# A change to a kernel

A Trainium2 kernel in Tile. Each change is traced through the code before it is run; then its result is given, and at the end why.

## The inputs

From the reference program:

~~~python
kernel_name = 'mk_seq_postln_d2_jaxref_r4_8a5948'
~~~

The reference program's inputs, by name, type and shape:

~~~text
L0_attn_x: float32 [4, 1024, 256]
L0_attn_Wq: float32 [256, 256]
L0_attn_Wk: float32 [256, 256]
L0_attn_Wv: float32 [256, 512]
L0_attn_Wg: float32 [256, 512]
L0_attn_Wgk1: float32 [256, 16]
L0_attn_Wgk2: float32 [16, 256]
L0_attn_bgk2: float32 [256]
L0_attn_Wo: float32 [512, 256]
L0_attn_rms_w: float32 [128]
L0_ffn_ln_gamma: float32 [256]
L0_ffn_ln_beta: float32 [256]
L0_ffn_router_w: float32 [8, 256]
L0_ffn_gate_up_w: float32 [8, 1536, 256]
L0_ffn_down_w: float32 [8, 256, 768]
L0_ffn_shared_gate_up_w: float32 [512, 256]
L0_ffn_shared_down_w: float32 [256, 256]
L1_attn_Wq: float32 [512, 256]
L1_attn_bq: float32 [512]
L1_attn_Wk: float32 [512, 256]
L1_attn_bk: float32 [512]
L1_attn_Wv: float32 [256, 256]
L1_attn_bv: float32 [256]
L1_attn_Wo: float32 [256, 256]
L1_attn_bo: float32 [256]
L1_attn_head_norm_w: float32 [16, 16]
L1_attn_lq1: float32 [16, 16]
L1_attn_lk1: float32 [16, 16]
L1_attn_lq2: float32 [16, 16]
L1_attn_lk2: float32 [16, 16]
L1_ffn_Wr: float32 [256, 8]
L1_ffn_Wi: float32 [8, 256, 256]
L1_ffn_Wo: float32 [8, 256, 256]
~~~

## The kernel

This version passes the check below. Parts that the changes do not touch are left out, as marked.

~~~python
from contextlib import ExitStack
from itertools import zip_longest
import numpy as np
import concourse.bass as bass
import concourse.tile as tile
from concourse import mybir
from concourse.bass import ts
from concourse.masks import make_causal_mask, make_identity
from concourse._compat import with_exitstack
F32 = mybir.dt.float32
AF = mybir.ActivationFunctionType
ALU = mybir.AluOpType
AX = mybir.AxisListType
PSUM = bass.MemoryType.PSUM
P = 128
D = 256
DC = D // P
S = 1024
NT = S // P
E = 8
GH, GV, CH = 4, 512, 64
# ... lines 22 to 24 left out
AH, HD = 16, 16
LAMBDA_INIT = 0.2
SL = 32
VW = HD + 1
class Ctx:
    def __init__(self, tc, const, xres):
        self.tc, self.nc = tc, tc.nc
        self.const, self.xres = const, xres
# ... lines 33 to 42 left out
def layernorm(c, pool, out, src, eps=1e-5):
    nc = c.nc
    st = pool.tile([P, 6], F32, tag="ln_st", name="ln_st")
# ... lines 46 to 50 left out
def bc(ap, axis, n):
    a = ap.unsqueeze(axis)
    shape = list(a.shape)
    shape[axis] = n
    return a.to_broadcast(shape)
def top2(c, pool, logits, n):
    nc = c.nc
    def new(shape, name):
        return pool.tile(shape, F32, tag=name, name=name)
# ... lines 60 to 70 left out
    def first(src, k):
# ... lines 72 to 75 left out
        rk = new([P, n, E], f"t_rk{k}")
# ... lines 77 to 87 left out
def layer0_attention(c, B, x, xT, wq, wk, wv, wg, wgk1, wgk2a, wo, rms_w, router):
    tc, nc, ident = c.tc, c.nc, c.ident
    NG = 4
    GT = NG * P
    with ExitStack() as es:
        wp = es.enter_context(tc.tile_pool(name="a0_w", bufs=1))
        io = es.enter_context(tc.tile_pool(name="a0_io", bufs=2))
        gp = es.enter_context(tc.tile_pool(name="a0_g", bufs=2))
        sp = es.enter_context(tc.tile_pool(name="a0_s", bufs=2))
        st = es.enter_context(tc.tile_pool(name="a0_st", bufs=4))
        ps = es.enter_context(tc.tile_pool(name="a0_ps", bufs=2, space=PSUM))
        ps1 = es.enter_context(tc.tile_pool(name="a0_ps1", bufs=1, space=PSUM))
# ... lines 100 to 109 left out
        wv_s = weight(wv, GV, "wv_s")
        wo_s = wp.tile([P, GH, D], F32)
# ... lines 112 to 148 left out
        for grp in range(B * S // GT):
# ... lines 150 to 189 left out
            for pr in range(2):
                bp = ps1.tile([P, NG, P], F32, tag="bp", name="bp")
# ... lines 192 to 207 left out
                rp = ps1.tile([P, 2, D], F32, tag="bp", name="rp")
# ... lines 209 to 217 left out
            for tt in range(NG):
                vp = ps.tile([P, GV], F32, tag="proj", name="vp")
                rows(vp, wv_s, 0, GV, tt)
                nc.scalar.copy(v[:, tt, :], vp)
            for tt in range(NG):
# ... lines 223 to 236 left out
                before = []
                for ch in range(2):
# ... lines 239 to 245 left out
                    last = tt * P + ch * CH + CH - 1
# ... lines 247 to 270 left out
                sq = sp.tile([P, GH, P], F32, bufs=1)
                nc.scalar.activation(sq, op.rearrange("p (h f) -> p h f", h=GH), AF.Square)
                ss = st.tile([P, GH], F32)
# ... lines 274 to 281 left out
                tp = ps1.tile([P, GH, P], F32, tag="tp", name="tp")
# ... lines 283 to 286 left out
                yp = ps1.tile([P, D], F32, tag="tp", name="yp")
# ... lines 288 to 293 left out
        for _ in ahead:
            pass
def transposed(c, ps, tag, src):
    tp = ps.tile([P, DC, P], F32, tag=tag, name="tp")
    for d in range(DC):
        c.nc.tensor.transpose(tp[:, d, :], src[:, ts(d, P)], c.ident)
    return tp
class Router:
    def __init__(self, c, es, B, gamma, beta, rwT, sguT, sdT):
        tc, nc = c.tc, c.nc
        T = B * S
        TT = T // P
        U32 = mybir.dt.uint32
        kp = es.enter_context(tc.tile_pool(name="r0_k", bufs=1))
        st = es.enter_context(tc.tile_pool(name="r0_st", bufs=4))
        self.es2 = ExitStack()
        wp = self.es2.enter_context(tc.tile_pool(name="r0_w", bufs=1, side="right"))
        sp = self.es2.enter_context(tc.tile_pool(name="r0_s", bufs=1, side="right"))
# ... lines 312 to 332 left out
        at = wp.tile([P, 2, TT], F32)
# ... lines 334 to 337 left out
        def shared(b, h, pg, pu, py):
# ... lines 339 to 349 left out
            for i in range(HB // P):
                acc = c.xres[b * NT + h * (HB // P) + i]
                yp = py[0].tile([P, D], F32, tag=py[1], name="yp")
# ... lines 353 to 355 left out
        def route(b, py, pg, pu):
            lg = sp.tile([P, NT, E], F32, tag="lgs", name="lgs")
            xns = []
            for i in range(NT):
                h, k = divmod(i, HB // P)
# ... lines 361 to 364 left out
                xns.append(xn)
                layernorm(c, st, xn, c.xres[b * NT + i])
                yield
                tp = transposed(c, py[0], py[1], xn)
                for d in range(DC):
                    nc.vector.tensor_scalar(
                        nT[:, d, ts(k, P)], tp[:, d, :], gb[:, 0, d : d + 1], gb[:, 1, d : d + 1],
                        ALU.mult, ALU.add,
                    )
                yield
                lp = py[0].tile([P, E], F32, tag=py[1], name="lg")
                mm(nc, lp, [(nT[:, d, ts(k, P)], rw[:, d, :]) for d in range(DC)])
                nc.scalar.copy(lg[:, i, :], lp)
                yield
                if k == HB // P - 1 and b < B - 2:
                    yield from shared(b, h, pg, pu, py)
            _, oh1, oh2, v1, v2 = top2(c, sp, lg, NT)
            yield
            bs = ts(b, NT)
            nc.vector.tensor_copy(ohs[:, 0, bs, :], oh1)
            nc.vector.tensor_copy(ohs[:, 1, bs, :], oh2)
            d2 = sp.tile([P, NT], F32)
            nc.vector.tensor_tensor(d2, v2, v1, ALU.subtract)
            nc.scalar.activation(d2, d2, AF.Exp)
            g1 = sp.tile([P, NT], F32)
            nc.vector.tensor_scalar(g1, d2, 1.0, None, ALU.add)
            nc.vector.reciprocal(gates[:, 0, bs], g1)
            nc.vector.tensor_tensor(gates[:, 1, bs], d2, gates[:, 0, bs], ALU.mult)
            oh = sp.tile([P, NT, E], F32)
            nc.vector.tensor_tensor(oh, oh1, oh2, ALU.add)
# ... lines 395 to 397 left out
            for i in range(b * NT, b * NT + NT):
                nc.vector.tensor_tensor(free[:, i + 1, :], nt[:, 1, i - b * NT, :], free[:, i, :], ALU.add)
            row = sp.tile([P, NT, E], F32)
            nc.vector.tensor_tensor(row, nt[:, 0], free[:, bs, :], ALU.add)
            for k, o in enumerate((oh1, oh2)):
                r = sp.tile([P, NT, E], F32, tag=f"r{k}", name=f"r{k}")
                nc.vector.tensor_tensor(r, row, o, ALU.mult)
                nc.vector.tensor_reduce(at[:, k, bs], r, AX.X, ALU.add)
            ri = sp.tile([P, 2, NT], U32)
            nc.vector.tensor_copy(ri, at[:, :, bs])
            for i in range(NT):
                for k in range(2):
                    s = nc.gpsimd.indirect_dma_start(
                        rows, bass.IndirectOffsetOnAxis(ap=ri[:, k, i : i + 1], axis=0), xns[i], None
                    )
                    for o in sent:
                        tc.declare_no_dep(s.ins, o.ins, reason="no two tokens have the same row")
                    sent.append(s)
                yield
        self.kp, self.st, self.gb = kp, st, gb
        self.ohs, self.gates, self.at, self.free, self.iEW = ohs, gates, at, free, iEW
        self.route, self.shared = route, shared
def layer0_ffn(c, es0, B, r, wpk):
    tc, nc = c.tc, c.nc
    T = B * S
    TT = T // P
    RB = 256
    NB = 2 * T // RB + E - 1
    NJ = RB // P
    U32 = mybir.dt.uint32
    W1 = DC * 2 * FF
    st0 = r.st
    yp0 = es0.enter_context(tc.tile_pool(name="f0_yt", bufs=3, reuse_waits="tile"))
    ohs, gates, at, free, iEW, gb, rows = r.ohs, r.gates, r.at, r.free, r.iEW, r.gb, r.rows
    with ExitStack() as es:
        wp = es.enter_context(tc.tile_pool(name="f0_w", bufs=1, reuse_waits="tile"))
        ep = es.enter_context(tc.tile_pool(name="f0_e", bufs=2, reuse_waits="tile"))
        sp = es.enter_context(tc.tile_pool(name="f0_s", bufs=3, reuse_waits="tile"))
        pt = es.enter_context(tc.tile_pool(name="f0_pt", bufs=2, space=PSUM, reuse_waits="tile"))
        pg = es.enter_context(tc.tile_pool(name="f0_pg", bufs=2, space=PSUM, reuse_waits="tile"))
        pu = es.enter_context(tc.tile_pool(name="f0_pu", bufs=2, space=PSUM, reuse_waits="tile"))
        py = es.enter_context(tc.tile_pool(name="f0_py", bufs=2, space=PSUM, reuse_waits="tile"))
        outs = tc.dram_tile([NB * RB, D], F32, name="f0_outs")
        def count(shape, pattern, base, mult):
            k = wp.tile(shape, F32, name=f"n{len(consts)}", tag=f"n{len(consts)}")
            nc.gpsimd.iota(k, pattern=pattern, base=base, channel_multiplier=mult, allow_small_or_imprecise_dtypes=True)
            consts.append(k)
# ... lines 445 to 452 left out
        rest = (
            step for b in range(B - 2, B) for h in range(2) for step in r.shared(b, h, ps[1], ps[2], ps[0])
        )
        for k, _ in enumerate(r.route(B - 1, *ps)):
            if k > 3 * NT and k % 2:
                next(rest, None)
# ... lines 459 to 462 left out
        first = wp.tile([P, E + 1], F32)
        nc.vector.memset(first, 0.0)
        nb = wp.tile([P, E], F32)
        nc.vector.tensor_reduce(nb, more, AX.X, ALU.add)
        for e in range(E):
            nc.vector.tensor_tensor(first[:, e + 1 : e + 2], first[:, e : e + 1], nb[:, e : e + 1], ALU.add)
        of = wp.tile([P, NB, E], F32)
        lt = wp.tile([P, NB, E], F32)
        nc.vector.tensor_tensor(of, bc(iNB, 2, E), bc(first[:, 0:E], 1, NB), ALU.is_ge)
        nc.vector.tensor_tensor(lt, bc(iNB, 2, E), bc(first[:, 1 : E + 1], 1, NB), ALU.is_lt)
        nc.vector.tensor_tensor(of, of, lt, ALU.mult)
        def pick(v, name):
            nc.vector.tensor_tensor(lt, of, bc(v, 1, NB), ALU.mult)
            r = wp.tile([P, NB], F32, tag=name, name=name)
            nc.vector.tensor_reduce(r, lt, AX.X, ALU.add)
# ... lines 478 to 480 left out
        nc.vector.tensor_scalar(ex, ex, float(P), iP, ALU.mult, ALU.add)
        nc.vector.tensor_copy(wi, ex)
        off = wp.tile([P, E], F32)
        nc.vector.scalar_tensor_tensor(off, first[:, 0:E], -float(RB), iEW, ALU.mult, ALU.add)
        end = wp.tile([P, E], F32)
        nc.vector.tensor_scalar(end, free[:, TT, :], -1.0, None, ALU.add)
        start = pick(off, "start")
        nc.vector.scalar_tensor_tensor(start, iNB, float(RB), start, ALU.mult, ALU.add)
        last = pick(end, "last")
        xf = wp.tile([P, NB, NJ], F32)
        nc.vector.tensor_tensor(xf, bc(start, 2, NJ), bc(iJ, 1, NB), ALU.add)
        nc.vector.tensor_tensor(xf, xf, bc(last, 2, NJ), ALU.min)
        xi = wp.tile([P, NB, NJ], U32)
        nc.vector.tensor_copy(xi, xf)
        for _ in rest:
            pass
# ... lines 497 to 500 left out
        nc.vector.tensor_reduce(less, of2, AX.X, ALU.add)
        nc.vector.tensor_tensor(less, at, less, ALU.subtract)
        yi = r.kp.tile([P, 2, TT], U32, name="yi", tag="yi")
        nc.vector.tensor_copy(yi, less)
        def rows_of(i):
            w = ep.tile([P, W1 + NF * D], F32, tag="w", name="w")
            nc.gpsimd.indirect_dma_start(w, None, wpk, bass.IndirectOffsetOnAxis(ap=wi[:, i : i + 1], axis=0))
            tp = pt.tile([P, DC, NJ, P], F32, tag="t", name="tx")
            for j in range(NJ):
                x = sp.tile([P, D], F32, tag="xg", name="xg", bufs=4)
                nc.gpsimd.indirect_dma_start(
                    x, None, rows, bass.IndirectOffsetOnAxis(ap=xi[:, i, j : j + 1], axis=0)
                )
                for d in range(DC):
                    nc.tensor.transpose(tp[:, d, j, :], x[:, ts(d, P)], c.ident)
            nT = sp.tile([P, DC, RB], F32, tag="nTb", name="nTb", bufs=2)
            for d in range(DC):
                nc.vector.tensor_scalar(
                    nT[:, d, :], tp[:, d].rearrange("p j q -> p (j q)"), gb[:, 0, d : d + 1],
                    gb[:, 1, d : d + 1], ALU.mult, ALU.add,
# ... lines 521 to 523 left out
        for i in range(NB):
            w1, w2, nT = ahead
            hT = sp.tile([P, NF, RB], F32, tag="hT", name="hT", bufs=2)
            for f in range(0, NF, 2):
                gps = pg.tile([P, 2, RB], F32, tag="g", name="gpb")
                ups = pu.tile([P, 2, RB], F32, tag="u", name="upb")
                for k in range(2):
                    mm(nc, gps[:, k, :], [(w1[:, d, ts(f + k, P)], nT[:, d, :]) for d in range(DC)])
                for k in range(2):
                    mm(nc, ups[:, k, :], [(w1[:, d, ts(NF + f + k, P)], nT[:, d, :]) for d in range(DC)])
                sg = sp.tile([P, 2, RB], F32, tag="sg", name="sgb")
                nc.scalar.activation(sg, gps, AF.Silu)
                nc.vector.tensor_tensor(hT[:, f : f + 2, :], ups, sg, ALU.mult)
            if i + 1 < NB:
                ahead = rows_of(i + 1)
            yp = py.tile([P, NJ, D], F32, tag="y", name="ypb")
            for j in range(NJ):
                mm(nc, yp[:, j, :], [(hT[:, f, ts(j, P)], w2[:, f, :]) for f in range(NF)])
# ... lines 542 to 571 stand in the diff
        nc.sync.dma_start(wv_s, wvT.rearrange("(c p) f -> p c f", p=P))
        wo_s = wp.tile([P, DC, D], F32)
        nc.sync.dma_start(wo_s, woT.rearrange("(c p) f -> p c f", p=P))
        hw = wp.tile([P, DC], F32)
        nc.sync.dma_start(hw, hnw.rearrange("(c p) -> p c", p=P), allow_slow_non_contiguous=True)
        for d in range(DC):
            nc.vector.tensor_scalar(
                wo_s[:, d, :], wo_s[:, d, :], hw[:, d : d + 1], 1.0 - LAMBDA_INIT, ALU.mult, ALU.mult
            )
        bqk_b = wp.tile([P, 2, 512], F32)
        nc.sync.dma_start(bqk_b, bqk.partition_broadcast(P))
        bv_b = wp.tile([P, D], F32)
        nc.sync.dma_start(bv_b, bv.partition_broadcast(P))
        bo_b = wp.tile([P, D], F32)
        nc.sync.dma_start(bo_b, bo.partition_broadcast(P))
        tr = wp.tile([P, NT, 2, 3, 8], F32)
        nc.sync.dma_start(tr, trig.rearrange("(t p) u k f -> p t u k f", p=P))
        lam = wp.tile([P, AH, 2], F32)
        nc.vector.memset(lam, 1.0)
        ls = wp.tile([P, 2, AH], F32)
        with tc.tile_pool(name="a1_l", bufs=1, reuse_waits="tile") as lpool:
            lq = lpool.tile([P, 4, AH, HD], F32)
            nc.sync.dma_start(lq, lqk.partition_broadcast(P))
            lp = lpool.tile([P, 2, AH, HD], F32)
            nc.vector.tensor_tensor(lp[:, 0], lq[:, 0], lq[:, 1], ALU.mult)
            nc.vector.tensor_tensor(lp[:, 1], lq[:, 2], lq[:, 3], ALU.mult)
            nc.vector.tensor_reduce(ls, lp, AX.X, ALU.add)
        nc.scalar.activation(ls, ls, AF.Exp)
        ld = wp.tile([P, AH], F32)
        nc.vector.tensor_tensor(ld, ls[:, 1, :], ls[:, 0, :], ALU.subtract)
        nc.vector.tensor_scalar(lam[:, :, 1], ld, LAMBDA_INIT, None, ALU.subtract)
        BF = mybir.dt.bfloat16
        maskneg = wp.tile([P, 4, P], BF)
        ident16 = wp.tile([P, P], BF)
        with tc.tile_pool(name="a1_k", bufs=1, reuse_waits="tile") as kp:
            mask32 = kp.tile([P, P], F32)
# ... lines 608 to 617 stand in the diff
            nc.gpsimd.memset(w, 0.0)
            nc.gpsimd.memset(w[:, 1, :, HD : HD + 1], 1.0)
            qks.append(w)
        for i in range(2):
            va = wp.tile([P, NT, UH * VW + SL - VW], F32, tag=f"va{i}", name=f"va{i}")
            nc.gpsimd.memset(va, 1.0)
            vas.append(va)
# ... lines 625 to 666 stand in the diff
                for h in range(2):
                    turner.tensor_tensor(
                        r2[:, :, :, h, :], qk[:, :, :, 1 - h, :], bc(tr[:, i, :, 1 + h, :], 2, NS), ALU.mult
# ... lines 670 to 759 stand in the diff
                for j, q0 in parts:
                    if j >= qc * NQ:
                        nc.gpsimd.affine_select(
                            out=e[:, :, at : at + P], in_=e[:, :, at : at + P],
                            pattern=[[0, 2], [1, P]], compare_op=ALU.is_ge, fill=0.0,
# ... lines 765 to 785 stand in the diff
                rl = st.tile([P, NQ, 4], F32, tag="rl", name="rl")
                nc.vector.reciprocal(rl, tp[:, :, :, HD])
                h0 = hh * UH + 2 * g
                nc.vector.tensor_tensor(
                    rl, rl, bc(lam[:, h0 : h0 + 2, :].rearrange("p h k -> p (h k)"), 1, NQ), ALU.mult
                )
                on = sp.tile([P, NQ, 4, HD], F32, tag="on", name="on")
# ... lines 793 to 878 stand in the diff
    with ExitStack() as es:
        wp = es.enter_context(tc.tile_pool(name="f1_w", bufs=1, reuse_waits="tile"))
        lp = es.enter_context(tc.tile_pool(name="f1_l", bufs=2, reuse_waits="tile"))
        sp = es.enter_context(tc.tile_pool(name="f1_s", bufs=3, reuse_waits="tile"))
        st = es.enter_context(tc.tile_pool(name="f1_st", bufs=4, reuse_waits="tile"))
        pt = es.enter_context(tc.tile_pool(name="f1_pt", bufs=2, space=PSUM, reuse_waits="tile"))
        pl = es.enter_context(tc.tile_pool(name="f1_pl", bufs=1, space=PSUM, reuse_waits="tile"))
        py = es.enter_context(tc.tile_pool(name="f1_py", bufs=5, space=PSUM, reuse_waits="tile"))
        rw = wp.tile([P, DC, E], F32)
        nc.sync.dma_start(rw, wr.rearrange("(c p) e -> p c e", p=P))
        ws = [wp.tile([P, DC, EC, D], F32, tag=f"w{i}", name=f"w{i}") for i in range(E // EC)]
        for e in range(E):
            a = lp.tile([P, DC, D], F32, tag="wi", name="wi")
            nc.sync.dma_start(a, wiT[e].rearrange("(c p) f -> p c f", p=P))
            b = lp.tile([P, DC, D], F32, tag="wo", name="wo")
            nc.sync.dma_start(b, wo[e].rearrange("(c p) f -> p c f", p=P))
            wps = py.tile([P, DC, D], F32, tag="yp", name="wps")
            for d in range(DC):
                mm(nc, wps[:, d, :], [(a[:, h, ts(d, P)], b[:, h, :]) for h in range(DC)])
            nc.scalar.copy(ws[e // EC][:, :, e % EC, :], wps)
        xTs = [wp.tile([P, DC, P], F32, tag=f"xT{t}", name=f"xT{t}") for t in range(B * NT)]
        combs = []
        def route(b):
            lg = pl.tile([P, NT, E], F32, tag="lg", name="lg")
            for i in range(NT):
                t = b * NT + i
                tp = transposed(c, pt, "tp", c.xres[t])
                nc.scalar.copy(xTs[t], tp)
                mm(nc, lg[:, i, :], [(xTs[t][:, d, :], rw[:, d, :]) for d in range(DC)])
                yield
            pr, oh1, oh2, _, _ = top2(c, sp, lg, NT)
            oh = sp.tile([P, NT, E], F32)
            nc.vector.tensor_tensor(oh, oh1, oh2, ALU.add)
            comb = wp.tile([P, NT, E], F32, tag=f"comb{b}", name=f"comb{b}")
            nc.vector.tensor_tensor(comb, pr, oh, ALU.mult)
            combs.append(comb)
        def mix(t):
            acc, comb = c.xres[t], combs[t // NT]
            for j in range(E // EC):
                yp = py.tile([P, EC, D], F32, tag="yp", name="yp")
                mm(nc, yp, [(xTs[t][:, d, :], ws[j][:, d]) for d in range(DC)])
                for k in range(EC):
                    e = j * EC + k
                    nc.vector.scalar_tensor_tensor(
                        acc, yp[:, k, :], comb[:, t % NT, e : e + 1], acc, ALU.mult, ALU.add
                    )
            y = sp.tile([P, D], F32)
            layernorm(c, st, y, acc)
            nc.sync.dma_start(out[ts(t, P), :], y)
        for _ in route(0):
            pass
        for b in range(B):
            ahead = route(b + 1) if b + 1 < B else iter(())
            for i in range(NT):
                mix(b * NT + i)
                next(ahead, None)
            for _ in ahead:
                pass
@with_exitstack
def kernel_body(ctx, tc, a, out, phases=(0, 1, 2, 3)):
    nc = tc.nc
    T = a["x"].shape[0]
    B = T // S
    const = ctx.enter_context(tc.tile_pool(name="const", bufs=1))
    xpool = ctx.enter_context(tc.tile_pool(name="xres", bufs=1))
    xres = [xpool.tile([P, D], F32, tag=f"x{t}", name=f"x{t}") for t in range(T // P)]
    c = Ctx(tc, const, xres)
    c.ident = const.tile([P, P], F32, name="ident", tag="ident")
    make_identity(nc, c.ident)
    c.neghalf = const.tile([P, 1], F32, name="neghalf", tag="neghalf")
    nc.vector.memset(c.neghalf, -0.5)
    c.rev = const.tile([P, E], F32, name="rev", tag="rev")
    for e in range(E):
        nc.vector.memset(c.rev[:, e : e + 1], float(E - e))
    router = Router(c, ctx, B, a["m_gamma"], a["m_beta"], a["m_rwT"], a["m_sguT"], a["m_sdT"])
    if 0 in phases:
        layer0_attention(
            c, B, a["x"], a["xT"], a["g_wq"], a["g_wk"], a["g_wv"], a["g_wg"], a["g_wgk1"], a["g_wgk2"],
            a["g_wo"], a["g_rms"], router,
        )
# ... lines 959 to 972 stand in the diff
        for t in range(T // P):
            nc.sync.dma_start(out[ts(t, P), :], xres[t])
def rope_table():
    half = HD // 2
    inv = (np.float32(1.0) / np.float32(10000.0) ** (np.arange(half, dtype=np.float32) / np.float32(half)))
    ang = np.arange(S, dtype=np.float32)[:, None] * inv.astype(np.float32)[None, :]
    cos, sin = np.cos(ang), np.sin(ang)
    k = np.stack([cos, -sin, sin], axis=1)
    return np.ascontiguousarray(np.stack([k * np.float32(HD**-0.5), k], axis=1).astype(np.float32))
def experts(gu, dn):
    gu = gu.reshape(E, DC, P, 2 * FF).transpose(0, 2, 1, 3).reshape(E * P, -1)
    dn = dn.reshape(E, NF, P, D).transpose(0, 2, 1, 3).reshape(E * P, -1)
    return np.concatenate([gu, dn], axis=1)
def layouts(i):
    def t(w):
        return np.swapaxes(np.asarray(w), -1, -2)
    x = np.asarray(i["L0_attn_x"]).reshape(-1, D)
    wq, wk = np.asarray(i["L1_attn_Wq"]), np.asarray(i["L1_attn_Wk"])
    bq, bk = np.asarray(i["L1_attn_bq"]), np.asarray(i["L1_attn_bk"])
    wqk = np.concatenate([wq.reshape(2, 256, D), wk.reshape(2, 256, D)], axis=1)
    bqk = np.concatenate([bq.reshape(2, 256), bk.reshape(2, 256)], axis=1)
    got = {
        "x": x,
        "xT": t(x),
# ... lines 997 to 1010 left out
        "d_wqkT": wqk.transpose(2, 0, 1),
        "d_bqk": bqk,
        "d_wvT": t(i["L1_attn_Wv"]),
        "d_bv": i["L1_attn_bv"],
        "d_woT": t(i["L1_attn_Wo"]),
        "d_bo": i["L1_attn_bo"],
        "d_hnw": np.asarray(i["L1_attn_head_norm_w"]).reshape(-1),
        "d_lqk": np.stack([np.asarray(i[f"L1_attn_{n}"]) for n in ("lq1", "lk1", "lq2", "lk2")]),
        "d_trig": rope_table(),
# ... lines 1020 to 1023 left out
    return {n: np.ascontiguousarray(np.asarray(v)) for n, v in got.items()}
def build(arrays, phases=(0, 1, 2, 3)):
    import concourse.bacc as bacc
    nc = bacc.Bacc("TRN2", target_bir_lowering=False, num_devices=1)
    aps = {
        n: nc.dram_tensor(f"in_{n}", v.shape, mybir.dt.from_np(v.dtype), kind="ExternalInput").ap()
        for n, v in arrays.items()
    }
    out = nc.dram_tensor("out_x", arrays["x"].shape, F32, kind="ExternalOutput").ap()
# ... lines 1033 to 1035 left out
def kernel(**inputs):
    from concourse.bass_utils import run_bass_kernel_spmd
    arrays = layouts(inputs)
    nc = build(arrays)
    r = run_bass_kernel_spmd(nc, [{f"in_{n}": v for n, v in arrays.items()}], core_ids=[0])
    return r.results[0]["out_x"].reshape(np.asarray(inputs["L0_attn_x"]).shape)
~~~

## The check

Each version is built for the chip and then run in the instruction-level simulator with its race detector on. The run must end, and the outputs must be finite and agree with the reference within bounds. A version can fail by a data race, a semaphore race, a deadlock, NaN or inf, wrong values, a read of memory that it has not written, or a refusal by the build. The simulator fills memory that was never written with NaN and refuses most reads of bytes that still belong to an earlier tile. Tile gives a tile its slot at its first write; tiles of one tag take their slots in the order in which the code first writes them, while other ready work may be reordered; a deadlock over slots is found when the kernel is built.

## Change 1, to the kernel above

~~~diff
--- before.py
+++ after.py
@@ -542,30 +542,34 @@
             y = sp.tile([P, NJ, D], F32, tag="yb", name="yb")
             nc.scalar.copy(y, yp)
             nc.sync.dma_start(outs[ts(i, RB), :].rearrange("(j p) d -> p j d", p=P), y)
-    def combine(t):
+    def combine(t, after=None):
         acc = c.xres[t]
         for k in range(2):
             y = yp0.tile([P, D], F32, tag="yt", name="yt")
-            nc.gpsimd.indirect_dma_start(
+            f = nc.gpsimd.indirect_dma_start(
                 y, None, outs, bass.IndirectOffsetOnAxis(ap=yi[:, k, t : t + 1], axis=0)
             )
+            if after is not None:
+                tc.add_manual_dep(
+                    f.ins, after.ins.name, mybir.DependencyInfo(mybir.DependencyClass.NoSync, mybir.DependencyReason.DATA),
+                    reason="not before it is wanted",
+                )
             nc.vector.scalar_tensor_tensor(acc, y, gates[:, k, t : t + 1], acc, ALU.mult, ALU.add)
         layernorm(c, st0, acc, acc)
     return combine
-def layer1_attention(c, B, wqkT, bqk, wvT, bv, woT, bo, hnw, lqk, trig, combine):
-    tc, nc, ident = c.tc, c.nc, c.ident
+class Layer1Attention:
     UH = AH // 2
     NG = UH // 2
     NS = 2 * UH
     QC = 512
     NQ = QC // P
-    LAG = 1
-    BIG = 3.0e38
-    with ExitStack() as es:
+    STEPS = 20
+    LAG = STEPS + 2
+    def __init__(self, c, es, wqkT, bqk, wvT, bv, woT, bo, hnw, lqk, trig):
+        tc, nc, ident = c.tc, c.nc, c.ident
+        UH, NS = self.UH, self.NS
+        BIG = 3.0e38
         wp = es.enter_context(tc.tile_pool(name="a1_w", bufs=1, reuse_waits="tile"))
-        pp = es.enter_context(tc.tile_pool(name="a1_p", bufs=3, space=PSUM, reuse_waits="tile"))
-        po = es.enter_context(tc.tile_pool(name="a1_o", bufs=1, space=PSUM, reuse_waits="tile"))
-        pm = es.enter_context(tc.tile_pool(name="a1_m", bufs=1, space=PSUM, reuse_waits="tile"))
         wqk_s = wp.tile([P, DC, 2, 512], F32)
         nc.sync.dma_start(wqk_s, wqkT.rearrange("(c p) u f -> p c u f", p=P))
         wv_s = wp.tile([P, DC, D], F32)
@@ -608,10 +612,6 @@
             make_causal_mask(nc, mask32, mask_val=-1e30)
             nc.vector.tensor_copy(maskneg, bc(mask32, 1, 4))
             nc.vector.tensor_copy(ident16, ident)
-        bp = es.enter_context(tc.tile_pool(name="a1_b", bufs=2, reuse_waits="tile"))
-        sp = es.enter_context(tc.tile_pool(name="a1_s", bufs=2, reuse_waits="tile"))
-        ee = es.enter_context(tc.tile_pool(name="a1_e", bufs=4, reuse_waits="tile"))
-        st = es.enter_context(tc.tile_pool(name="a1_st", bufs=4, reuse_waits="tile"))
         qks, vas, tops = [], [], []
         for i in range(2):
             w = wp.tile([P, 2, NS, SL], F32, tag=f"qks{i}", name=f"qks{i}")
@@ -625,42 +625,57 @@
             top = wp.tile([P, 4, NT, 8], F32, tag=f"top{i}", name=f"top{i}")
             nc.gpsimd.memset(top, BIG)
             tops.append(top)
-        turn = 0
+        self.wqk_s, self.wv_s, self.wo_s, self.bqk_b, self.bv_b, self.bo_b = wqk_s, wv_s, wo_s, bqk_b, bv_b, bo_b
+        self.tr, self.lam, self.maskneg, self.ident16 = tr, lam, maskneg, ident16
+        self.qks, self.vas, self.tops = qks, vas, tops
+    def run(self, c, B, combine):
+        tc = c.tc
+        with ExitStack() as es:
+            self.pp = es.enter_context(tc.tile_pool(name="a1_p", bufs=3, space=PSUM, reuse_waits="tile"))
+            self.po = es.enter_context(tc.tile_pool(name="a1_o", bufs=1, space=PSUM, reuse_waits="tile"))
+            self.pm = es.enter_context(tc.tile_pool(name="a1_m", bufs=1, space=PSUM, reuse_waits="tile"))
+            self.bp = es.enter_context(tc.tile_pool(name="a1_b", bufs=2, reuse_waits="tile"))
+            self.sp = es.enter_context(tc.tile_pool(name="a1_s", bufs=2, reuse_waits="tile"))
+            self.ee = es.enter_context(tc.tile_pool(name="a1_e", bufs=4, reuse_waits="tile"))
+            self.st = es.enter_context(tc.tile_pool(name="a1_st", bufs=4, reuse_waits="tile"))
+            for i in range(NT):
+                combine(i)
+            with tc.manual_schedule(engines={mybir.EngineType.PE}):
+                self.steps(c, B, combine)
+    def steps(self, c, B, combine):
+        tc, nc, ident = c.tc, c.nc, c.ident
+        UH, NG, NS, QC, NQ = self.UH, self.NG, self.NS, self.QC, self.NQ
+        pp, po, pm, bp, sp, ee, st = self.pp, self.po, self.pm, self.bp, self.sp, self.ee, self.st
+        wqk_s, wv_s, wo_s, bqk_b, bv_b, bo_b = self.wqk_s, self.wv_s, self.wo_s, self.bqk_b, self.bv_b, self.bo_b
+        tr, lam, maskneg, ident16 = self.tr, self.lam, self.maskneg, self.ident16
         xTs, o, kTs, qTs = {}, {}, {}, {}
         def work(u, name):
             if u == 0:
                 return pp.tile([P, 2, QC], F32, tag="sc", name=name)[:, 0, :]
             return pm.tile([P, QC], F32, tag="m", name=name)
-        def load_x(b, i):
-            if i == 0:
-                xTs[b] = bp.tile([P, DC, S], F32, tag="xT", name="xT", bufs=1)
-            tp = work(2 * b, "tp")[:, 0:D].rearrange("p (d q) -> p d q", d=DC)
-            for d in range(DC):
-                nc.tensor.transpose(tp[:, d, :], c.xres[b * NT + i][:, ts(d, P)], ident)
-            nc.scalar.copy(xTs[b][:, :, ts(i, P)], tp)
-        def to_slots(u, out, src):
-            tp = work(u, "tps").rearrange("p (g q) -> p g q", g=NG)
-            for g in range(NG):
-                nc.tensor.transpose(tp[:, g, :], src[:, 4 * g : 4 * g + 4, :], ident)
-            nc.scalar.copy(out, tp)
         def prepare(u):
-            nonlocal turn
             b, hh = divmod(u, 2)
             kT = kTs[u] = bp.tile([P, NG, S], F32, tag="kT", name="kT")
             qT = qTs[u] = bp.tile([P, NG, S], F32, tag="qT", name="qT")
-            va = vas[u % 2]
-            for i in range(NT):
-                if hh == 0:
-                    load_x(b, i)
-                    yield
-                elif b + 1 < B:
-                    combine(b * NT + NT + i)
-                xT = xTs[b]
-                w = qks[turn]
-                turn = (turn + 1) % 2
+            va = self.vas[u % 2]
+            if hh == 0:
+                xTs[b] = bp.tile([P, DC, S], F32, tag="xT", name="xT", bufs=1)
+            xT = xTs[b]
+            def inputs(tp, i):
+                v = tp.rearrange("p (d q) -> p d q", d=DC)
+                for d in range(DC):
+                    nc.tensor.transpose(v[:, d, :], c.xres[b * NT + i][:, ts(d, P)], ident)
+                nc.scalar.copy(xT[:, :, ts(i, P)], v)
+            def to_slots(out, src):
+                tp = work(u, "tps").rearrange("p (g q) -> p g q", g=NG)
+                for g in range(NG):
+                    nc.tensor.transpose(tp[:, g, :], src[:, 4 * g : 4 * g + 4, :], ident)
+                nc.scalar.copy(out, tp)
+            def turn(i):
+                w = self.qks[i % 2]
                 qkp = work(u, "qkp")
                 mm(nc, qkp, [(xT[:, d, ts(i, P)], wqk_s[:, d, hh, :]) for d in range(DC)])
-                qk = sp.tile([P, 2, NS, 2, 8], F32)
+                qk = sp.tile([P, 2, NS, 2, 8], F32, tag="qk", name="qk")
                 nc.vector.tensor_tensor(qk.rearrange("p u s h f -> p (u s h f)"), qkp, bqk_b[:, hh, :], ALU.add)
                 turner = nc.vector if u == 0 else nc.gpsimd
                 r2 = sp.tile([P, 2, NS, 2, 8], F32, tag="rot2", name="rot2")
@@ -670,90 +685,118 @@
                     )
                 v = qk.rearrange("p u s h f -> p u (s h) f")
                 turner.tensor_tensor(v, v, bc(tr[:, i, :, 0, :], 2, 2 * NS), ALU.mult)
-                turner.tensor_tensor(
+                last = turner.tensor_tensor(
                     w.rearrange("p u s w -> p (u s) w")[:, :, 0:HD],
                     qk.rearrange("p u s h f -> p (u s) (h f)"),
                     r2.rearrange("p u s h f -> p (u s) (h f)"), ALU.add,
                 )
-                yield
-                vp = work(u, "vp")[:, 0 : UH * HD].rearrange("p (h f) -> p h f", f=HD)
+                if hh == 1 and b + 1 < B:
+                    combine(b * NT + NT + i, last)
+            def values(i):
+                m = work(u, "vp")
+                vp = m[:, 0 : UH * HD].rearrange("p (h f) -> p h f", f=HD)
                 mm(nc, vp, [(xT[:, d, ts(i, P)], wv_s[:, d, ts(hh, P)]) for d in range(DC)])
                 nc.vector.tensor_tensor(
                     va[:, i, 0 : UH * VW].rearrange("p (h w) -> p h w", w=VW)[:, :, 0:HD], vp,
                     bv_b[:, ts(hh, P)].rearrange("p (h w) -> p h w", w=HD), ALU.add,
                 )
+                if hh == 0 and i + 1 < NT:
+                    inputs(m[:, UH * HD : UH * HD + D], i + 1)
+            if hh == 0:
+                inputs(work(u, "tp")[:, 0:D], 0)
                 yield
-                to_slots(u, kT[:, :, ts(i, P)], w[:, 1])
-                yield
-                to_slots(u, qT[:, :, ts(i, P)], w[:, 0])
-                yield
+            for i in range(NT + 1):
+                if i < NT:
+                    turn(i)
+                    yield
+                if i:
+                    to_slots(kT[:, :, ts(i - 1, P)], self.qks[(i - 1) % 2][:, 1])
+                    yield
+                if i < NT:
+                    values(i)
+                    yield
+                if i:
+                    to_slots(qT[:, :, ts(i - 1, P)], self.qks[(i - 1) % 2][:, 0])
+                    yield
         banks = [([(i, i, i + 1) for i in range(4)], (slice(0, 4), slice(7, 8)), True)]
         banks += [([(i, i, i + 1) for i in range(4, 8)], (slice(4, 8), slice(7, 8)), True)]
         banks += [([(i, 0, 4)], (slice(i, i + 1), slice(0, 4)), False) for i in range(4, 8)]
         banks += [([(2, 0, 2), (6, 4, 6)], (slice(2, 7, 4), slice(4, 6)), False)]
         banks += [([(3, 0, 2), (7, 4, 6)], (slice(3, 8, 4), slice(4, 6)), False)]
         banks += [([(i, i - 1, i) for i in (1, 3, 5, 7)], (slice(1, 8, 2), slice(6, 7)), False)]
-        def maxima(n):
+        def maxima(n, t):
             u, g = divmod(n, NG)
-            kT, qT, top = kTs[u], qTs[u], tops[n % 2]
-            for parts, (ri, rk), diag in banks:
-                for pair in range(2):
-                    sc = pp.tile([P, 2, QC], F32, tag="sc", name="sc")
-                    if diag:
-                        for half in range(2):
-                            nc.tensor.matmul(
-                                sc[:, half, :], lhsT=ident16, rhs=maskneg.rearrange("p b k -> p (b k)"),
-                                start=True, stop=False,
-                            )
-                    at = 0
-                    for n, (i, k0, k1) in enumerate(parts):
-                        w = (k1 - k0) * P
-                        for half in range(2):
-                            s = 2 * pair + half
-                            sl = slice(SL * s, SL * s + SL)
-                            nc.tensor.matmul(
-                                sc[:, half, at : at + w], lhsT=qT[sl, g, ts(i, P)],
-                                rhs=kT[sl, g, k0 * P : k1 * P], start=not diag,
-                                stop=not diag or n == len(parts) - 1,
-                            )
-                        at += w
-                    out = top[:, 2 * pair : 2 * pair + 2, ri, rk]
-                    nc.vector.tensor_reduce(
-                        out, sc.rearrange("p h (a b k) -> p h a b k", a=out.shape[2], k=P), AX.X, ALU.max,
-                        negate=True,
+            kT, qT, top = kTs[u], qTs[u], self.tops[n % 2]
+            k, pair = divmod(t, 2)
+            parts, (ri, rk), diag = banks[k]
+            sc = pp.tile([P, 2, QC], F32, tag="sc", name="sc")
+            todo = []
+            if diag:
+                for half in range(2):
+                    nc.tensor.matmul(
+                        sc[:, half, :], lhsT=ident16, rhs=maskneg.rearrange("p b k -> p (b k)"),
+                        start=True, stop=False,
                     )
-                    yield
+            at = 0
+            for k, (i, k0, k1) in enumerate(parts):
+                w = (k1 - k0) * P
+                for half in range(2):
+                    s = 2 * pair + half
+                    sl = slice(SL * s, SL * s + SL)
+                    todo.append(
+                        (sc[:, half, at : at + w], qT[sl, g, ts(i, P)], kT[sl, g, k0 * P : k1 * P],
+                         not diag, not diag or k == len(parts) - 1)
+                    )
+                at += w
+            def after():
+                out = top[:, 2 * pair : 2 * pair + 2, ri, rk]
+                nc.vector.tensor_reduce(
+                    out, sc.rearrange("p h (a b k) -> p h a b k", a=out.shape[2], k=P), AX.X, ALU.max,
+                    negate=True,
+                )
+            return todo, after
+        def least(n):
+            u, g = divmod(n, NG)
             nm = st.tile([P, 4, NT], F32, tag="nm", name="nm")
-            nc.vector.tensor_reduce(nm, top, AX.X, ALU.min)
-            tp = pm.tile([4 * NT, P], F32, tag="m", name="tpm")
-            nc.tensor.transpose(tp, nm.rearrange("p s i -> p (s i)"), ident)
-            nmT = st.tile([4 * NT, P], F32, tag="nmT", name="nmT")
-            nc.vector.tensor_copy(nmT, tp)
-            for s in range(4):
-                r = SL * s + HD
-                nc.sync.dma_start(
-                    qT[r : r + 1, g, :].rearrange("o (i q) -> o i q", q=P), nmT[NT * s : NT * s + NT, :]
-                )
-            yield
-        def attend(n):
+            nc.vector.tensor_reduce(nm, self.tops[n % 2], AX.X, ALU.min)
+            def job():
+                tp = pm.tile([4 * NT, P], F32, tag="m", name="tpm")
+                nc.tensor.transpose(tp, nm.rearrange("p s i -> p (s i)"), ident)
+                nmT = st.tile([4 * NT, P], F32, tag="nmT", name="nmT")
+                nc.vector.tensor_copy(nmT, tp)
+                for s in range(4):
+                    r = SL * s + HD
+                    nc.sync.dma_start(
+                        qTs[u][r : r + 1, g, :].rearrange("o (i q) -> o i q", q=P), nmT[NT * s : NT * s + NT, :]
+                    )
+            return job
+        items = []
+        for qc in range(S // QC):
+            d0 = qc * NQ
+            of = [[(j, 0)] for j in range(d0 + 1)] + [[(d0 + 1, P), (d0 + 3, 3 * P)], [(d0 + 2, 2 * P)]]
+            items += [(qc, parts, k == 0, k == len(of) - 1) for k, parts in enumerate(of)]
+        assert 2 * len(items) == self.STEPS and 2 * len(banks) == self.STEPS - 2
+        es_, oas = {}, {}
+        def numerators(n, t):
             u, g = divmod(n, NG)
-            b, hh = divmod(u, 2)
-            kT, qT, va = kTs[u], qTs[u], vas[u % 2]
-            if hh == 0 and g == 0:
-                o[b] = bp.tile([P, NT, AH, HD], F32, tag="o", name="o", bufs=2)
-            def numerators(qc, parts, pair):
-                w = sum(QC - q0 for _, q0 in parts)
-                sc = pp.tile([P, 2, QC], F32, tag="sc", name="sa")
-                at = 0
-                for j, q0 in parts:
-                    for half in range(2):
-                        s = 2 * pair + half
-                        sl = slice(SL * s, SL * s + SL)
-                        nc.tensor.matmul(
-                            sc[:, half, at : at + QC - q0], lhsT=kT[sl, g, ts(j, P)],
-                            rhs=qT[sl, g, qc * QC + q0 : (qc + 1) * QC], start=True, stop=True,
-                        )
-                    at += QC - q0
+            kT, qT = kTs[u], qTs[u]
+            k, other = divmod(t, 2)
+            pair = 1 - other
+            qc, parts, _, _ = items[k]
+            w = sum(QC - q0 for _, q0 in parts)
+            sc = pp.tile([P, 2, QC], F32, tag="sc", name="sa")
+            todo = []
+            at = 0
+            for j, q0 in parts:
+                for half in range(2):
+                    s = 2 * pair + half
+                    sl = slice(SL * s, SL * s + SL)
+                    todo.append(
+                        (sc[:, half, at : at + QC - q0], kT[sl, g, ts(j, P)],
+                         qT[sl, g, qc * QC + q0 : (qc + 1) * QC], True, True)
+                    )
+                at += QC - q0
+            def after():
                 e = ee.tile([P, 2, QC], F32, tag="e", name="e")
                 nc.scalar.activation(e[:, :, 0:w], sc[:, :, 0:w], AF.Exp)
                 at = 0
@@ -765,21 +808,33 @@
                             base=0, channel_multiplier=-1,
                         )
                     at += QC - q0
-                return e
-            def values(oa, es_, qc, parts):
-                at = 0
-                for j, q0 in parts:
-                    for s in range(4):
-                        h = 2 * g + s // 2
-                        nc.tensor.matmul(
-                            oa[SL * s : SL * s + SL, q0:QC],
-                            lhsT=va[:, j, h * VW : h * VW + SL], rhs=es_[s // 2][:, s % 2, at : at + QC - q0],
-                            start=j == 0, stop=j == qc * NQ + 2,
-                        )
-                    at += QC - q0
-            def combine(oa, qc):
-                ot = sp.tile([P, QC], F32, tag="ot", name="ot")
-                nc.scalar.copy(ot, oa)
+                es_[pair] = e
+            return todo, after
+        def values_of(n, k):
+            u, g = divmod(n, NG)
+            b, hh = divmod(u, 2)
+            va = self.vas[u % 2]
+            qc, parts, first, last = items[k]
+            if first:
+                oas[0] = po.tile([P, QC], F32, tag="oa", name="oa")
+            if hh == 0 and g == 0 and k == 0:
+                o[b] = bp.tile([P, NT, AH, HD], F32, tag="o", name="o", bufs=2)
+            oa, ob = oas[0], o[b]
+            at = 0
+            for p, (j, q0) in enumerate(parts):
+                for s in range(4):
+                    h = 2 * g + s // 2
+                    nc.tensor.matmul(
+                        oa[SL * s : SL * s + SL, q0:QC],
+                        lhsT=va[:, j, h * VW : h * VW + SL], rhs=es_[s // 2][:, s % 2, at : at + QC - q0],
+                        start=first and p == 0, stop=last and p == len(parts) - 1,
+                    )
+                at += QC - q0
+            if not last:
+                return None
+            ot = sp.tile([P, QC], F32, tag="ot", name="ot")
+            nc.scalar.copy(ot, oa)
+            def job():
                 tp = pm.tile([P, NQ, 4, SL], F32, tag="m", name="tpo")
                 for i in range(NQ):
                     nc.tensor.transpose(tp[:, i, :, :], ot[:, ts(i, P)], ident)
@@ -793,86 +848,87 @@
                 nc.vector.tensor_tensor(on, tp[:, :, :, 0:HD], bc(rl, 3, HD), ALU.mult)
                 ov = on.rearrange("p q (h k) f -> p q h k f", k=2)
                 nc.gpsimd.tensor_tensor(
-                    o[b][:, qc * NQ : (qc + 1) * NQ, h0 : h0 + 2, :], ov[:, :, :, 0, :], ov[:, :, :, 1, :], ALU.add
+                    ob[:, qc * NQ : (qc + 1) * NQ, h0 : h0 + 2, :], ov[:, :, :, 0, :], ov[:, :, :, 1, :], ALU.add
                 )
-            late = []
-            def finish():
-                oa, done, qc, parts, last = late.pop(0)
-                values(oa, done, qc, parts)
-                if last:
-                    combine(oa, qc)
-            for qc in range(S // QC):
-                d0 = qc * NQ
-                items = [[(j, 0)] for j in range(d0 + 1)]
-                items += [[(d0 + 1, P), (d0 + 3, 3 * P)], [(d0 + 2, 2 * P)]]
-                oa = po.tile([P, QC], F32, tag="oa", name="oa")
-                for k, parts in enumerate(items):
-                    e1 = numerators(qc, parts, 1)
-                    yield
-                    e0 = numerators(qc, parts, 0)
-                    late.append((oa, (e0, e1), qc, parts, k == len(items) - 1))
-                    if len(late) > 1:
-                        finish()
-                    yield
-            finish()
-            yield
-        def project(b, i):
+            return job
+        def project(b, i, banks, tag):
             t = b * NT + i
             ob = o[b]
-            sq = sp.tile([P, AH, HD], F32)
+            sq = sp.tile([P, AH, HD], F32, tag="sq", name="sq")
             nc.gpsimd.tensor_tensor(sq, ob[:, i], ob[:, i], ALU.mult)
-            ss = st.tile([P, AH], F32)
+            ss = st.tile([P, AH], F32, tag="ss", name="ss")
             nc.vector.tensor_reduce(ss, sq, AX.X, ALU.add)
             rs = rsqrt(c, st, ss, 1.0 / HD, 1e-6, AH, "hn")
             on = sp.tile([P, AH, HD], F32, tag="onn", name="onn")
             nc.gpsimd.tensor_tensor(on, ob[:, i], bc(rs, 2, HD), ALU.mult)
-            tp = transposed(c, pm, "m", on.rearrange("p h f -> p (h f)"))
-            oT = sp.tile([P, DC, P], F32)
-            nc.scalar.copy(oT, tp)
-            xb = sp.tile([P, D], F32)
+            xb = sp.tile([P, D], F32, tag="xb", name="xb")
             nc.gpsimd.tensor_tensor(xb, c.xres[t], bo_b, ALU.add)
             yield
-            yp = pm.tile([P, D], F32, tag="m", name="yp")
+            tp = transposed(c, banks, tag, on.rearrange("p h f -> p (h f)"))
+            oT = sp.tile([P, DC, P], F32, tag="oT", name="oT")
+            nc.scalar.copy(oT, tp)
+            yield
+            yp = banks.tile([P, D], F32, tag=tag, name="yp")
             mm(nc, yp, [(oT[:, d, :], wo_s[:, d, :]) for d in range(DC)])
             nc.vector.tensor_tensor(xb, yp, xb, ALU.add)
             layernorm(c, st, c.xres[t], xb)
-            yield
-        def taken(gen, n):
-            for _ in range(n):
-                next(gen, None)
-                yield
-        def beside(streams):
-            most = max(n for n, _ in streams)
-            for t in range(most):
-                for n, gen in streams:
-                    if (t + 1) * n // most > t * n // most:
-                        next(gen, None)
-            for _, gen in streams:
-                for _ in gen:
+        U, N, STEPS, LAG = 2 * B, 2 * B * NG, self.STEPS, self.LAG
+        US = STEPS * NG
+        for _ in prepare(0):
+            pass
+        due, soon = [], []
+        prep, left, outs = iter(()), 0, []
+        for s in range(N * STEPS + LAG):
+            n1, t1 = divmod(s, STEPS)
+            n2, t2 = divmod(s - LAG, STEPS)
+            first = maxima(n1, t1) if n1 < N and t1 < STEPS - 2 else ([], lambda: None)
+            second = numerators(n2, t2) if n2 >= 0 else ([], lambda: None)
+            for pieces in zip_longest(first[0], second[0]):
+                for piece in pieces:
+                    if piece is not None:
+                        out, l, r, start, stop = piece
+                        nc.tensor.matmul(out, lhsT=l, rhs=r, start=start, stop=stop)
+            first[1]()
+            second[1]()
+            if soon:
+                job = values_of(*soon.pop())
+                if job:
+                    due.append((s + 1, job))
+            if n2 >= 0 and t2 % 2:
+                soon.append((n2, t2 // 2))
+            if n1 < N and t1 == STEPS - 2:
+                due.insert(0, (s + 1, least(n1)))
+            u, k = divmod(s, US)
+            if u + 1 < U and k == LAG + 2:
+                prep, left = prepare(u + 1), US - k
+            if s % (2 * US) == LAG + 4 and s > 2 * US:
+                b = s // (2 * US) - 1
+                outs = [project(b, i, pm, "m") for i in range(NT)]
+            if outs and (s - LAG) % STEPS == 6:
+                p = outs.pop(0)
+                next(p)
+                for d in (6, 12):
+                    due.append((s + d, lambda p=p: next(p, None)))
+            at = next((i for i, (d, _) in enumerate(due) if d <= s), None)
+            if at is not None:
+                due.pop(at)[1]()
+            elif left:
+                next(prep, None)
+            left -= left > 0
+            if u + 1 < U and k == US - 1:
+                for _ in prep:
                     pass
-        for i in range(NT):
-            combine(i)
-        U, N = 2 * B, 2 * B * NG
-        steps = [NT * (5 if u % 2 == 0 else 4) for u in range(U)]
-        prep = (step for u in range(U) for step in prepare(u))
-        for _ in taken(prep, steps[0]):
-            pass
-        for n in range(N + LAG):
-            streams = []
-            if n < N:
-                streams.append((21, maxima(n)))
-            if n >= LAG:
-                streams.append((21, attend(n - LAG)))
-            u, k = divmod(n, NG)
-            if u + 1 < U and k >= LAG:
-                at = [steps[u + 1] * (k + d - LAG) // (NG - LAG) for d in (0, 1)]
-                streams.append((at[1] - at[0], taken(prep, at[1] - at[0])))
-            if n - LAG >= 2 * NG:
-                streams.append((2, project(*divmod(n - LAG - 2 * NG, 2 * NG))))
-            beside(streams)
-        for m in range(N - 2 * NG, N):
-            for _ in project(*divmod(m, 2 * NG)):
-                pass
+        if soon:
+            due.append((0, values_of(*soon.pop())))
+        for _, job in due:
+            job()
+        outs = [project(B - 1, i, pp, "sc") for i in range(NT)]
+        for i in range(NT + 1):
+            if i < NT:
+                next(outs[i])
+                next(outs[i])
+            if i:
+                next(outs[i - 1], None)
 def layer1_ffn(c, B, wr, wiT, wo, out):
     tc, nc = c.tc, c.nc
     EC = 2
@@ -959,14 +1015,15 @@
     else:
         for t in range(T // P):
             nc.sync.dma_start(xres[t], a["x"][ts(t, P), :])
+    second = Layer1Attention(
+        c, ctx, a["d_wqkT"], a["d_bqk"], a["d_wvT"], a["d_bv"], a["d_woT"], a["d_bo"], a["d_hnw"], a["d_lqk"],
+        a["d_trig"],
+    )
     if 1 in phases:
         combine = layer0_ffn(c, ctx, B, router, a["m_w"])
         router.es2.close()
     if 2 in phases:
-        layer1_attention(
-            c, B, a["d_wqkT"], a["d_bqk"], a["d_wvT"], a["d_bv"], a["d_woT"], a["d_bo"], a["d_hnw"], a["d_lqk"],
-            a["d_trig"], combine,
-        )
+        second.run(c, B, combine)
     if 3 in phases:
         layer1_ffn(c, B, a["e_wr"], a["e_wiT"], a["e_wo"], out)
     else:
~~~

### Trace

1. Hunks in order.
 - `combine(t, after=None)`: optional NoSync edge from the gather into `y` (tag "yt") to `after`.
 - `Layer1Attention.__init__`: pool a1_w (weights, `qks`, `vas`, `tops`) now opens before `layer0_ffn`; `STEPS = 20`, `LAG = 22`.
 - `run`: PSUM pools pp(3), po(1), pm(1) and SBUF pools bp, sp, ee(4), st; PE placed under `manual_schedule`.
 - `prepare`: split into `turn`, `values`, `to_slots`, `inputs`; "vp" and "tp" share one "m" tile.
 - `maxima(n, t)`, `numerators(n, t)`: one PSUM tile "sc" each, returning a list of matmuls and an `after`.
 - `least`: negated maxima written into row HD of each slot of `qT`.
 - `values_of(n, k)`: tile "oa", reading tiles "e" through the dict `es_`.
 - `project`: three stages, with pool and tag as arguments.
 - The main loop over `s`, with `soon`, `due`, `prep` and `outs`.
 - `kernel_body`: constructs `second` before the ffn, then calls `second.run`.

2. Does a1_w fit beside the ffn pools? Its large tiles are wqk_s 8192, qks 2 x 4096, vas 2 x 4832, bqk_b 4096, wv_s and wo_s 2048 each, tops 2 x 1024 bytes; roughly 41 KB. The ffn weight tile depends on FF and NF, defined in lines left out, and the total is not formed here. Nothing printed shows an overflow.

3. Constants. For qc 0, `of` has 1 + 2 = 3 items; for qc 1, d0 = 4 gives 5 + 2 = 7. Ten items, so 2*10 = 20 = STEPS. `banks` has 1+1+4+1+1+1 = 9 entries, 18 = STEPS - 2. Both asserts hold.

4. Does the new edge in `combine` join different engines without a wait? It is passed only for `hh == 1`, so u is odd and `turner` is `nc.gpsimd`. The gather also issues from gpsimd. It is a scheduling order only; data dependencies on `y`, `yi` and `acc` are still tracked. Nothing is lost there.

5. `prepare(0)`, first trips. `inputs(..., 0)` writes xT block 0; `turn(0)` writes qks[0]; `values(0)` writes va block 0 and inputs block 1. Then `turn(1)` reads block 1 and writes qks[1]; `to_slots` reads qks[0]. `turn(2)` rewrites qks[0] only after both `to_slots` reads for i = 0. At i = 8 only the two `to_slots` run. Every block of xT precedes its reader in the code, so the order is sound.

6. Can PE in written order block on the single "m" slot? Each user (`turn`, `values`, `to_slots`, the opening `inputs`, the `least` job, the `tpo` job, the last two `project` stages) allocates, fills and evacuates its tile within one call. No later PE instruction is needed to release an earlier "m" tile. "sc" tiles are likewise read by the `after` of the same step, and "oa" by the copy to `ot` before the next `first`. No cycle appears.

7. Is `least` in time? Group n finishes maxima at t1 = 17; the job is put at the front of `due` at t1 = 18 and runs at s = 20n+19. Numerators of n start at s = 20n+22. The row writes precede the reads in the code, so the dependency is recorded in the right direction. `kT` of unit u+1 reuses the slot of u-1; preparation begins at k = 24, while u-1's last numerators fall at k = 21. That closes.

8. Now `es_` across steps. `numerators` has `k, other = divmod(t, 2)` and `pair = 1 - other`, and its `after` ends with `es_[pair] = e`. The dict is keyed by pair only. The loop body runs `second[1]()`, then `if soon: job = values_of(*soon.pop())`, then `if n2 >= 0 and t2 % 2: soon.append((n2, t2 // 2))`. Which "e" does `values_of` see?
 - s = 22, t2 = 0, k = 0: es_[1] = e0 (slot 0).
 - s = 23, t2 = 1: es_[0] = e1 (slot 1); `soon` is empty, then (0, 0) is appended.
 - s = 24, t2 = 2, k = 1: `second[1]()` sets es_[1] = e2 (slot 2). Only afterwards does `values_of(0, 0)` run, reading `es_[s // 2]`: slots s = 0, 1 take e1, while s = 2, 3 take e2.
 So item 0's values for pair 1 are multiplied by the numerators of item 1. The tuple in `soon` carries only n and k, and `values_of` looks the dict up when called, so no saved reference closes this. The removed code kept `(e0, e1)` inside `late`, which held the proper tiles.

9. Are the mistaken reads at least of written bytes? Item 0 is [(0, 0)], w = 512; item 1 is [(1, 128), (3, 384)], w = 384 + 128 = 512. The first mistaken read covers 0:512 of e2, all written by `nc.scalar.activation(e[:, :, 0:w], ...)`; finite but wrong.
 Next: s = 25, t2 = 3 sets es_[0] = e3 and appends (0, 1). At s = 26, t2 = 4, k = 2: item 2 is [(2, 256)], w = 256. es_[1] = e4, and only columns 0:256 are written; the affine select touches 128 columns inside those. Then `values_of(0, 1)` reads `es_[1][:, s % 2, 0:384]` and 384:512.
 Columns 256:512 of e4 were never written. With four slots, e4 takes slot 0, whose bytes there came from e0 (w = 512). This is a read of bytes still belonging to an earlier tile, certain on every schedule since it follows from the trace order.

10. Does that cause a slot deadlock first? e0 has no reader except its own exp and select, so it is released and e4 gets its slot. PE's read of e4 waits on its writers, which are earlier. No cycle. The last trip behaves likewise: the remaining `soon` entry is drained after the loop, when nothing overwrites es_.

11. `project`: first at s = 186 for b = 0, with `(186 - 22) % 20 == 4`, so stages start at s = 188; `o[0]` is complete a few steps after s = 182. Eight starts fit in 160 steps. No second fault here.

12. Weighing. Two consequences of one fault: wrong pair-1 numerators from item 0 on, visible only at the output, and the read of unwritten columns 256:512 of e4 while item 1 is accumulated, which stops the simulator in the first group. The second is met first and does not depend on the schedule. Space stays unproven but without evidence against it. The forecast is a refused read of stale tile bytes.

Verdict before the run: it reads memory that it has not written, or goes out of bounds (chance of passing: 4 in 100).

### Result

The version read memory that it had not written, or went out of bounds.

~~~text
RuntimeError: Attempt to read data for sbuf tensor e_8569 (id: 1269) accessed memory that's potentially conflicting with
  - e_8474 (line 800, id: 1254)
~~~

## Trying a fix

Steps 8 and 9 found this fault: likely `e_8569` (id 1269) is e4 and `e_8474` (id 1254), allocated at line 800, is e0, whose slot it took. A repair must store item k's pair of tiles in `soon` before `es_` is overwritten.

~~~diff
--- before.py
+++ after.py
@@ -811,5 +811,5 @@
                 es_[pair] = e
             return todo, after
-        def values_of(n, k):
+        def values_of(n, k, es_):
             u, g = divmod(n, NG)
             b, hh = divmod(u, 2)
@@ -896,5 +896,5 @@
                     due.append((s + 1, job))
             if n2 >= 0 and t2 % 2:
-                soon.append((n2, t2 // 2))
+                soon.append((n2, t2 // 2, (es_[0], es_[1])))
             if n1 < N and t1 == STEPS - 2:
                 due.insert(0, (s + 1, least(n1)))
~~~

At odd `t2` both entries belong to item k, and the parameter now supplies exactly those tiles, also in the drain after the loop. Four slots suffice: e4 is first written at s = 26, while e0 and e1 are last read at s = 24. No space is added. The remaining risk is a fault later in the run, such as a race in `project` or the reordered preparation, which the early stop hid. Chance of passing: 87 in 100.

The patched version passed the check.

The run confirms that the patched version ends with right values under the race detector; it was not run on a chip. The patch cures the fault: each entry of `soon` now carries its own two tiles. It gives up no overlap and no part of the change. The cause's "must store" is too strong: calling `values_of` before `second[1]()` would also find the right pair, though no run tried that.

## Why change 1 failed

The deciding rule, that most reads of bytes still belonging to an earlier tile are refused, comes from the check; the early overwrite comes from the code. Before the change, each entry of `late` carried `(e0, e1)`, so a late `values` call still got its own item's tiles. A chip would be harmed too: by the code, pair-1 values use the next item's numerators, so the output is wrong (not run).

The trace in hindsight. Step 8 decided it, by running s = 22 to 24 and finding that `soon` carries only n and k; step 9 carried it to the refused read. Both hold on a recount. The message confirms an e tile read over an earlier e tile's bytes, as step 9 forecast. Step 2's space doubt rested on left-out FF and NF; reaching the simulator settles that the build found room. Step 10's claim of no slot deadlock agrees with that, and the patched version's pass shows no second fault behind the first in this check.

To carry over. When a loop is restructured so that a consumer runs a step after its producer, check that the entry that holds each tile is not overwritten within that delay: list, per step, which tile each dict entry holds at the moment of the late lookup, and compare its written width with the width read.
